# A change to a kernel

A Trainium2 kernel in raw Bass. Each change is traced through the code before it is run; then its result is given, and at the end why.

## The inputs

The reference program's inputs, by name, type and shape:

~~~text
x: float32 [16, 256, 256]
ctx_1024: float32 [16, 256, 256]
g_xattn: float32 [1]
g_ffn: float32 [1]
L0_xattn_W_kv: float32 [512, 256]
L0_xattn_b_kv: float32 [512]
L0_xattn_W_out: float32 [256, 256]
L0_xattn_b_out: float32 [256]
L0_ffn_gate_w: float32 [8, 256]
L0_ffn_w1: float32 [8, 256, 1024]
L0_ffn_w2: float32 [8, 1024, 256]
~~~

## The kernel

This version passes the check below. Parts that the changes do not touch are left out, as marked.

~~~python
from contextlib import ExitStack
import concourse.bass as bass
from concourse import mybir
def flamingo_gated_block_kernel(nc, x, ctx_in, g_xattn, g_ffn, W_kv, b_kv, W_out, b_out, gate_w, w1, w2, out):
    fp32 = mybir.dt.float32
    bf16 = mybir.dt.bfloat16
    f32r = mybir.dt.float32r
    u32 = mybir.dt.uint32
    ALU = mybir.AluOpType
    ACT = mybir.ActivationFunctionType
    AX = mybir.AxisListType
    B, T, D = x.shape
    E, _, F = w1.shape
    P = 128
    H = 16
    DK = D // H
    CAP = 2 * T // E
    G = 4
    BG = B // G
    J = T // P
    TG = BG * J
    DC = D // P
    FC = F // P
    PR = BG // 2
    START, EARLY, LATE, FIRST_ROUTING, ROUTING = (11, 11), (12, 11), (12, 13), (4, 13), (4, 13)
    HR = 8
    HV, HP = max(LATE), H - min(ROUTING)
    EPS = 1e-5
    Q = 4
    FQ = F // Q
    NT = G * TG
    NE = G * E
    LAG = 3
    XB = 6
    N0 = E + LAG
    R0 = BG * E
# ... lines 37 to 42 stand in the diff
    plain = [u for u in range(NT) if u not in AHEAD]
    order = {u: j for j, u in enumerate(plain)}
    routing = lambda s: s % TG == 2 and s > TG
    with_x = lambda t: t < N0 - 2 or routing(t + 1)
    x2_steps = lambda t: 3 * t - sum(with_x(u) for u in range(t))
    heads = lambda t: (START if t == 0 else FIRST_ROUTING if t == N0 - 1 else EARLY if t < N0 - 1 else
                       ROUTING if routing(t) else LATE)
    Sc_count = lambda t: t + 1 + min(t, N0 - 2)
    quarters = lambda s: [divmod(i, Q) for i in range(3 * s + min(s, 2), 3 * s + 3 + min(s + 1, 2))] if s < N0 - 1 else []
    assert 2 * CAP == P and TG == E and BG == 4 and n1 == NE - E - 2
# ... lines 53 to 56 left out
    w1_q = w1.rearrange("e (c p) (q f) -> e q p c f", p=P, q=Q)
    w2_d = w2.rearrange("e (f p) d -> e p f d", p=P)
    w1x_d = nc.dram_tensor("w1_parts", [E * Q, P, 2, DC, FQ], fp32).ap()
    xn_d = [nc.dram_tensor(f"xn_scratch{g}", [TG * P, D], fp32).ap() for g in range(G)]
    es = ExitStack()
    with es:
        def sb(name, shape, dt=fp32):
            return es.enter_context(nc.sbuf_tensor(name, shape, dt))
        def sb_overlaid(first, second):
            with nc.sbuf_tensor(*first) as one:
                pass
            return one, sb(*second)
        def sem(name):
            return es.enter_context(nc.semaphore(name))
        def sems(name, k):
            return [sem(f"{name}{i}") for i in range(k)]
# ... lines 73 to 78 left out
        row_base = sb("row_base", [P, 2, PR])
        wkvT = sb("wkvT", [P, DC, 2 * D])
        woT = sb("woT", [P, DC, D])
        gwT = sb("gwT", [P, DC, E])
        bias_b = sb("bias_b", [3, 3 * D], bf16)
        xt = sb("xt", [P, XB, D])
        ct = sb("ct", [P, 2, D])
        ctT = sb("ctT", [P, DC, P])
# ... lines 87 to 93 stand in the diff
        tree_b = sb("tree_b", [P, HP * DK * 4])
        tree_c = sb("tree_c", [P, HP * DK * 2])
        S = sb("S", [P, H * DK])
        Sc = sb("Sc", [P, H * DK])
        Ex = sb("Ex", [P, H * DK])
        den = sb("den", [P, H])
        co = sb("co", [P, D])
        con = sb("con", [P, D])
        coT = sb("coT", [P, DC, P])
# ... lines 103 to 118 left out
        xnT = sb("xnT", [P, DC, P])
# ... lines 120 to 134 left out
        ids = sb("ids", [P, 2, PR * E], u32)
        gts = sb("gts", [P, 2, PR * E])
        xg = sb("xg", [P, 2, PR, D])
        xin = sb("xin", [P, 2, 2, DC, BG * CAP], f32r)
        hl, hT = sb_overlaid(("hl", [P, 2, FC, BG * CAP], f32r), ("hT", [P, 2, FC, BG * CAP], fp32))
        bias_pc = hT[0:1].rearrange("o a f n -> o (a f n)").bitcast(bf16)[:, 0:9 * D].rearrange("o (k n) -> o k n", k=3)
# ... lines 141 to 159 stand in the diff
        out_bias_scaled = sem("out_bias_scaled")
        setup_t, wkvT_ready, rest_ready = sem("setup_t"), sem("wkvT_ready"), sem("rest_ready")
        bias_rows, bias_step, bias_moved = sem("bias_rows"), sem("bias_step"), sem("bias_moved")
        grec_ready, eps_ready, ve_set, shift_ready = sem("grec_ready"), sem("eps_ready"), sem("ve_set"), sem("shift_ready")
        shift2_ready = sem("shift2_ready")
        x_loaded, c_loaded = sems("x_loaded", XB), sems("c_loaded", 2)
        ca_loaded, caT_psum, caT_ready, kva_psum, kva_ready = (
            sem("ca_loaded"), sem("caT_psum"), sem("caT_ready"), sem("kva_psum"), sem("kva_ready"))
        ctT_psum, ctT_ready, kv_psum, kvs_ready = sem("ctT_psum"), sem("ctT_ready"), sem("kv_psum"), sem("kvs_ready")
        x_step, vex_ready, x2_step, ve_ready, rs_ready = (
            sem("x_step"), sem("vex_ready"), sem("x2_step"), sem("ve_ready"), sem("rs_ready"))
        q_ready, xn_ready = sem("q_ready"), sem("xn_ready")
        prodv_s, prodp_s, tree_s = sem("prodv_s"), sem("prodp_s"), sem("tree_s")
        prods_ready, sums_psum = sem("prods_ready"), sem("sums_psum")
        Sv_done, Sp_done, mx_done, Sc_ready, E_ready, den_done, rden_done = (
            sem("Sv_done"), sem("Sp_done"), sem("mx_done"), sem("Sc_ready"), sem("E_ready"), sem("den_done"), sem("rden_done"))
        cov_done, cop_done, con_ready = sem("cov_done"), sem("cop_done"), sem("con_ready")
        coT_psum, coT_ready, wo_psum, x2_ready = sem("coT_psum"), sem("coT_ready"), sem("wo_psum"), sem("x2_ready")
        x2_stored, xn_stored = sems("x2_stored", 2), sems("xn_stored", 2)
        xnT_psum, xnT_ready, lg_psum, lg_ready = sem("xnT_psum"), sem("xnT_ready"), sem("lg_psum"), sem("lg_ready")
        gstep, gexp_ready, pr_ready, prT_psum, work_ready, found8, round_done, lists_ready = (
            sem("gstep"), sem("gexp_ready"), sem("pr_ready"), sem("prT_psum"), sem("work_ready"), sem("found8"),
            sem("round_done"), sem("lists_ready"))
        route_psum, ids_ready, gts_ready = sem("route_psum"), sem("ids_ready"), sem("gts_ready")
        index_cast, late_moved, earlier_set, gap_made, gap_kept = (
            sem("index_cast"), sem("late_moved"), sem("earlier_set"), sem("gap_made"), sem("gap_kept"))
# ... lines 186 to 195 stand in the diff
        @block.sync
        def _(sp):
            def load_x(t):
                if t >= XB:
                    sp.wait_ge(x2_ready, t - XB + 1)
                sp.dma_start(xt[:, t % XB, :], x_t[t]).then_inc(x_loaded[t % XB], 16)
            def load_c(t):
                if t in AHEAD:
                    return
                j = order[t]
                if j >= 2:
                    sp.wait_ge(ctT_psum, j - 1)
                sp.dma_start(ct[:, j % 2, :], c_t[t]).then_inc(c_loaded[j % 2], 16)
            def store_x2(t):
                sp.wait_ge(x2_ready, t + 1)
                sp.dma_start(o_t[t], x2[:, t % 2, :]).then_inc(x2_stored[t % 2], 16)
            def store_xn(t):
                sp.wait_ge(xn_ready, t + 1)
                sp.dma_start(xn_d[t // TG][P * (t % TG):P * (t % TG) + P, :], xn[:, t % 2, :]).then_inc(xn_stored[t % 2], 16)
# ... lines 215 to 221 stand in the diff
                sp.dma_start(w1raw[:, e % 2, k], w1_q[e, k]).then_inc(raw_loaded[e % 2][k], 16)
# ... lines 223 to 232 stand in the diff
            load_c(0)
            sp.dma_start(gates[:, 0:1], g_xattn.rearrange("(a n) -> a n", a=1).broadcast_to([P, 1])).then_inc(gates_loaded, 16)
            sp.dma_start(gates[:, 1:2], g_ffn.rearrange("(a n) -> a n", a=1).broadcast_to([P, 1])).then_inc(gates_loaded, 16)
            for a in range(DC):
                sp.dma_start(worow[:, a, :], W_out[P * a:P * (a + 1), :]).then_inc(rest_loaded, 16)
            sp.dma_start(gwrow[:, :], gate_w).then_inc(rest_loaded, 16)
            load_x(1)
            load_c(1)
            sp.wait_ge(bias_step, 10)
            for k in range(3):
                sp.dma_start(bias_b[k:k + 1, :], bias_pc[0:1, k, :]).then_inc(bias_moved, 16)
# ... lines 244 to 246 left out
            for e in range(2):
                for k in range(Q):
                    load_raw(e, k)
            for s in range(NT):
# ... lines 251 to 253 left out
                if s == 6:
                    for i, u in enumerate(AHEAD):
                        sp.dma_start(ca[:, i, :], c_t[u]).then_inc(ca_loaded, 16)
                if s == 5 or s == 7:
                    load_w2((s - 5) // 2)
                if s == N0 - 1:
                    for k in range(Q):
                        sp.wait_ge(parts_stored[k], 16 * E)
                        load_w1(0, k)
                if 0 <= n and n + 1 < NE:
                    for k in range(2):
                        load_w1(n + 1, k)
# ... lines 266 to 277 left out
                if 0 <= n and n + 1 < NE:
                    for k in range(2, Q):
                        load_w1(n + 1, k)
                if 0 < s <= NT:
                    store_x2(s - 1)
                if 1 <= n and n + 1 < NE:
                    load_w2(n + 1)
            for k in range(2):
                load_w1(n1, k)
            store_xn(NT - 2)
            store_x2(NT - 1)
            load_w1(n1, 2)
# ... lines 290 to 299 stand in the diff
                sp.wait_ge(done, 16 * NE)
        @block.gpsimd
        def _(pool):
            def share(heads, in0, in1, dst, n_tree, done, root=None):
                full = [P, heads, DK, DK]
                in0, in1 = in0.unsqueeze(1).broadcast_to(full), in1.unsqueeze(2).broadcast_to(full)
                pv = prod_p[:, 0:heads * DK * DK].rearrange("p (h a b) -> p h a b", a=DK, b=DK)
                pool.tensor_tensor(pv, in0, in1, ALU.mult).then_inc(prodp_s, 1)
# ... lines 308 to 310 left out
                src = prod_p[:, 0:heads * DK * DK].rearrange("p (r b) -> p r b", b=DK)
                for k, buf in enumerate((tree_a, tree_b, tree_c)):
                    w = DK >> (k + 1)
                    nxt = buf[:, 0:heads * DK * w].rearrange("p (r b) -> p r b", b=w)
                    pool.tensor_tensor(nxt, src[:, :, 0:w], src[:, :, w:2 * w], ALU.add).then_inc(tree_s, 1)
                    pool.wait_ge(tree_s, 3 * n_tree + k + 1)
                    src = nxt
                pool.tensor_tensor(dst.rearrange("p (r b) -> p r b", b=1), src[:, :, 0:1], src[:, :, 1:2], ALU.add).then_inc(done, 1)
# ... lines 319 to 328 left out
            def kv_rows(t):
                return kva[:, AHEAD.index(t), :] if t in AHEAD else kvs[:, t % 2, :]
            def scores(t):
# ... lines 332 to 335 left out
                pool.wait_ge(kvs_ready, t + 1)
# ... lines 337 to 339 left out
            def values(t):
                hc = heads(t)[1]
                Vv = kv_rows(t)[:, D:2 * D].rearrange("p (d t) -> p d t", t=DK)
                Ev = Ex[:, :].rearrange("p (h t) -> p h t", t=DK)[:, hc:H, :]
                pool.wait_ge(E_ready, t + 1)
                if t > 0:
# ... lines 346 to 353 stand in the diff
                if n >= 2:
                    pool.wait_ge(xt_psum, n - 1)
                for p in range(PR):
                    pool.indirect_dma_start(out=xg[:, n % 2, p, :], out_offset=None, in_=xn_d[g][:, :],
# ... lines 358 to 369 stand in the diff
                                            out_offset=bass.IndirectOffsetOnAxis(ap=ids[:, g % 2, p * E + e:p * E + e + 1], axis=0),
                                            in_=ys[:, n % 2, p, :], in_offset=None, element_offset=g * TG * P * D,
                                            compute_op=ALU.add).then_inc(added[p], 16)
            def rows_in(s):
                m = s - E - 1
                if m >= 0 and m % E != 0 and m < NE:
                    gather(m)
            def first_rows_in(s):
                m = s - E - 2
                if m >= 0 and m % E == 0 and m < NE:
                    gather(m)
            def rows_out(s):
                if 0 <= s - N0 - 2 < NE:
# ... lines 383 to 389 left out
            pool.tensor_scalar(minus_ident[:, :], ident[:, :], -1.0, None, ALU.mult).then_inc(minus_ready, 1)
            for beta in range(2):
                for p in range(PR):
                    ins = pool.memset(row_base[:, beta, p:p + 1], float(T * (2 * p + beta)))
            ins.then_inc(base_ready, 1)
# ... lines 395 to 411 left out
            gather(n1 + 1)
            rsqrt(NT + 3)
            add_rows(n1 - 3)
            add_rows(n1 - 2)
            gather(n1 + 2)
            gather(n1 + 3)
            add_rows(n1 - 1)
            add_rows(n1)
            for n in range(n1 + 4, NE):
                gather(n)
                add_rows(n - 3)
            for n in range(NE - 3, NE):
                add_rows(n)
        @block.vector
        def _(dve):
            def wait_apart(sem, value):
                dve.wait_ge(sem, value)
                dve.memset(spare[:, :], 0.0)
            def products(heads, in0, in1, dst, n, done):
# ... lines 431 to 433 left out
                dve.tensor_tensor(pv, in0, in1, ALU.mult).then_inc(prodv_s, 1)
                dve.wait_ge(prodv_s, n + 1)
                dve.tensor_reduce(dst, prod_v[:, 0:heads * DK * DK].rearrange("p (r b) -> p r b", b=DK), axis=AX.X, op=ALU.add).then_inc(done, 1)
            def summed_products(t, half):
# ... lines 438 to 447 left out
                else:
                    dve.wait_ge(kvs_ready, t + 1)
                dve.tensor_tensor(pv, Kp, qi, ALU.mult).then_inc(prods_ready, 1)
            def residual(t):
# ... lines 452 to 454 left out
                dve.tensor_tensor(x2[:, t % 2, :], S0[:, 0:D], xt[:, t % XB, :], ALU.add).then_inc(x2_ready, 1)
            def tile(t):
# ... lines 457 to 464 left out
                dve.wait_ge(kvs_ready, t + 1)
# ... lines 466 to 482 left out
                if summed(t):
                    dve.wait_ge(mx_done, Sc_count(t) - 1)
                    dve.tensor_tensor(Sd[:, 0:HR], Sm, sum_max[:, :].unsqueeze(2).broadcast_to([P, HR, DK]),
                                      ALU.subtract).then_inc(Sc_ready, 1)
                dve.wait_ge(mx_done, Sc_count(t))
                dve.tensor_tensor(Sd[:, h0:H], Sv[:, h0:H], row_max[:, h0:H].unsqueeze(2).broadcast_to([P, H - h0, DK]),
                                  ALU.subtract).then_inc(Sc_ready, 1)
# ... lines 490 to 496 left out
                dve.tensor_reduce(den[:, :], Ev, axis=AX.X, op=ALU.add).then_inc(den_done, 1)
                products(hc, Vp, Ev[:, 0:hc, :], co[:, 0:hc * DK], 2 * t + 1, cov_done)
                if 0 <= t - N0 + 1:
                    low_tokens(t - N0 + 1)
# ... lines 501 to 505 left out
                dve.wait_ge(cop_done, t + 1)
# ... lines 507 to 509 left out
                dve.tensor_tensor(con[:, :].rearrange("p (h d) -> p h d", d=DK), co[:, :].rearrange("p (h d) -> p h d", d=DK),
                                  row_rec.unsqueeze(2).broadcast_to([P, H, DK]), ALU.mult).then_inc(con_ready, 1)
# ... lines 512 to 514 left out
            def gate_start(g):
# ... lines 516 to 518 left out
                dve.tensor_tensor(v8(lgs), v8(lg), bc(gmx), ALU.subtract).then_inc(gstep, 1)
            def gate_probs(g):
# ... lines 521 to 525 left out
                dve.tensor_tensor(v8(pr), v8(pe_), bc(grec), ALU.mult).then_inc(pr_ready, 1)
# ... lines 527 to 530 left out
            def top_rounds(g, rounds):
                for r in rounds:
                    n = g * (CAP // 8) + r
                    eight = slice(8 * r, 8 * r + 8)
# ... lines 535 to 542 left out
            def lists_out(g):
# ... lines 544 to 548 left out
                dve.tensor_scalar(late_f[:, :], top_f[R0:R2, :], float(P), None, ALU.add).then_inc(late_moved, 1)
# ... lines 550 to 552 left out
                dve.tensor_tensor(id_gap[:, :], top_f[0:R0, :], backward(late_f), ALU.subtract).then_inc(gap_made, 1)
# ... lines 554 to 556 left out
                dve.tensor_tensor(id_gap[:, :], id_gap[:, :], earlier[:, :], ALU.mult).then_inc(gap_kept, 1)
                dve.wait_ge(gap_kept, g + 1)
                dve.tensor_tensor(lists2[:, 0], twice(id_gap[:, :]), twice(backward(late_f)), ALU.add).then_inc(lists_ready, 1)
# ... lines 560 to 563 left out
            def routes(g):
# ... lines 565 to 567 left out
                        dve.wait_ge(done, 16 * E * (g - 1))
                lists = XT[:, T:T + 2 * R0].rearrange("q (v p b e) -> q v p b e", v=2, b=2, e=E)
                for beta in range(2):
                    rows = slice(CAP * beta, CAP * (beta + 1))
                    dve.tensor_tensor(ids[rows, g % 2, :].rearrange("q (p e) -> q p e", e=E), lists[rows, 0, :, beta, :],
                                      row_base[rows, beta, :].unsqueeze(2).broadcast_to([CAP, PR, E]), ALU.add).then_inc(ids_ready, 1)
            def low_tokens(n):
# ... lines 575 to 602 stand in the diff
                src = row[0:1, 0:D].rearrange("o (t d two) -> o two t d", d=DK, two=2)
                hk = H // 2
                dve.tensor_copy(bias_row[0:1, D // 2 * half:D // 2 * (half + 1)].rearrange("o (t d) -> o t d", d=DK), src[:, 0])
                dve.tensor_copy(bias_row[0:1, D:2 * D].rearrange("o (d t) -> o t d", t=H)[:, hk * half:hk * (half + 1), :], src[:, 1]).then_inc(bias_rows, 1)
            def take_wkvT(c):
                dve.wait_ge(setup_t, c + 1)
                src = bank[4 + 2 * c]
# ... lines 610 to 613 left out
            for i, cols in enumerate((slice(0, 2 * D), slice(2 * D, 3 * D))):
                if i == 1:
                    for c in range(DC):
                        take_wkvT(c)
                    dve.wait_ge(out_bias_scaled, 1)
                for k in range(3):
                    dve.tensor_copy(bias_pc[0:1, k, cols], bias_row[0:1, cols]).then_inc(bias_step, 1)
                    dve.wait_ge(bias_step, 5 * i + 2 * k + 1)
                    if k < 2:
                        dve.tensor_tensor(bias_row[0:1, cols], bias_row[0:1, cols], bias_pc[0:1, k, cols], ALU.subtract).then_inc(bias_step, 1)
# ... lines 624 to 629 left out
            residual(NT - 1)
            low_tokens(n1)
            gate_start(gl)
            gate_probs(gl)
            take_probs(gl)
            top_rounds(gl, range(CAP // 16))
            low_tokens(n1 + 1)
# ... lines 637 to 643 stand in the diff
            def copy(dst, src, done):
                act.activation(dst, src, ACT.Copy).then_inc(done, 1)
            def take_caT(i):
                act.wait_ge(caT_psum, i + 1)
                if i >= 2:
                    act.wait_ge(kva_psum, i - 1)
                copy(caT[:, i % 2, :], YB[:, 0:D], caT_ready)
            def take_kva(i):
                act.wait_ge(kva_psum, i + 1)
                copy(kva[:, i, :], HB[i % 2][:, :], kva_ready)
            def take_ctT(t):
                if t in AHEAD:
# ... lines 656 to 658 left out
            def take_kv(t):
                if t in AHEAD:
                    act.wait_ge(kva_ready, NA)
                    act.wait_ge(con_ready, t - 1)
                    copy(KV[t % 2][:, :], kva[:, AHEAD.index(t), :], kvs_ready)
# ... lines 664 to 667 left out
                if t >= 2:
                    act.wait_ge(cop_done, t - 1)
                copy(kvs[:, t % 2, :], KV[t % 2][:, :], kvs_ready)
            def exponentials(t):
                act.wait_ge(Sc_ready, Sc_count(t))
                if t > 0:
                    act.wait_ge(cov_done, t)
                    act.wait_ge(cop_done, t)
                act.activation(Ex[:, :], Sc[:, :], ACT.Exp, scale=DK ** -0.5).then_inc(E_ready, 1)
# ... lines 677 to 679 left out
            def x_stats(t):
                act.wait_ge(x_loaded[t % XB], 16 * (t // XB) + 16)
                act.activation(x_junk[:, :], xt[:, t % XB, :], ACT.Copy, accum_out=x_sum[:, :]).then_inc(x_step, 1)
                act.wait_ge(x_step, 3 * t + 1)
                act.activation(x_mean[:, t % 4:t % 4 + 1], x_sum[:, :], ACT.Copy, scale=-1.0 / D).then_inc(x_step, 1)
# ... lines 685 to 690 left out
                act.activation(ve[:, 0:1], x_square[:, :], ACT.Identity, bias=eps[:, :], scale=1.0 / D).then_inc(vex_ready, 1)
            def x2_stats(t):
                if with_x(t):
# ... lines 694 to 696 left out
                    act.activation(x2[:, t % 2, :], S0[:, 0:D], ACT.Copy, accum_out=x2_sum[:, :]).then_inc(x2_ready, 1)
                    act.wait_ge(x2_ready, t + 1)
                else:
                    act.wait_ge(x2_ready, t + 1)
                    act.activation(x_junk[:, :], x2[:, t % 2, :], ACT.Copy, accum_out=x2_sum[:, :]).then_inc(x2_step, 1)
                    act.wait_ge(x2_step, x2_steps(t + 1) - 2)
                act.activation(x2_mean[:, t % 2:t % 2 + 1], x2_sum[:, :], ACT.Copy, scale=-1.0 / D).then_inc(x2_step, 1)
# ... lines 704 to 708 left out
                act.activation(ve[:, 1:2], x2_square[:, :], ACT.Identity, bias=eps[:, :], scale=1.0 / D).then_inc(ve_ready, 1)
            def make_q(t):
                act.wait_ge(rs_ready, t + 1)
                act.activation(x_shift[:, :], x_mean[:, t % 4:t % 4 + 1], ACT.Copy, scale=rs[:, t % 2, 0:1]).then_inc(shift_ready, 1)
# ... lines 713 to 716 left out
                act.activation(q[:, t % 2, :], xt[:, t % XB, :], ACT.Identity, bias=x_shift[:, :], scale=rs[:, t % 2, 0:1]).then_inc(q_ready, 1)
            def make_xn(t):
                act.wait_ge(rs_ready, t + 5)
                act.activation(x2_shift[:, :], x2_mean[:, t % 2:t % 2 + 1], ACT.Copy, scale=rs[:, t % 2, 1:2]).then_inc(shift2_ready, 1)
# ... lines 721 to 724 left out
                act.activation(xn[:, t % 2, :], x2[:, t % 2, :], ACT.Identity, bias=x2_shift[:, :], scale=rs[:, t % 2, 1:2]).then_inc(xn_ready, 1)
# ... lines 726 to 736 left out
            def take_probs(g):
# ... lines 738 to 740 left out
                copy(work[:, :], XT[0:R2, 0:P], work_ready)
            def take_gates(g):
                act.wait_ge(ids_ready, 2 * (g + 1))
                lists = XT[:, T:T + 2 * R0].rearrange("q (v p b e) -> q v p b e", v=2, b=2, e=E)
                for beta in range(2):
                    rows = slice(CAP * beta, CAP * (beta + 1))
                    act.activation(gts[rows, g % 2, :].rearrange("q (p e) -> q p e", e=E), lists[rows, 1, :, beta, :],
                                   ACT.Copy, scale=tanh_g[rows, 1:2]).then_inc(gts_ready, 1)
            def take_xh(n):
                act.wait_ge(xt_psum, n + 1)
# ... lines 751 to 771 stand in the diff
                    act.wait_ge(parts_stored[k], 16 * e)
                copy(w1s[:, k, 0], w1raw[:, e % 2, k], high_made)
            def take_low(e, k):
                act.wait_ge(low_psum, Q * e + k + 1)
                copy(w1s[:, k, 1], LB[(Q * e + k) % 3][:, :].rearrange("p (c f) -> p c f", c=DC), low_made)
            for a in range(DC):
# ... lines 778 to 788 left out
            act.activation(bias_row[0:1, 2 * D:3 * D], bias_row[0:1, 2 * D:3 * D], ACT.Copy, scale=tanh_g[0:1, 0:1]).then_inc(out_bias_scaled, 1)
# ... lines 790 to 793 left out
            for c in range(DC):
                act.wait_ge(setup_t, DC + c + 1)
                src = bank[5 + 2 * c]
                act.activation(woT[:, c, :], src[:, 0:D], ACT.Copy, scale=tanh_g[:, 0:1])
                act.activation(gwT[:, c, :], src[:, D:D + E], ACT.Copy).then_inc(rest_ready, 1)
# ... lines 799 to 830 left out
            for s in range(N0 - 1, NT):
                n = s - N0
                if routing(s):
# ... lines 834 to 868 left out
                    continue
# ... lines 870 to 891 left out
                elif s + 1 < NT:
# ... lines 893 to 896 left out
            n = n1 - 1
# ... lines 898 to 926 left out
            for n in range(NE - E, NE):
                gelu(n, 0)
                gelu(n, 1)
                if n + 1 < NE:
# ... lines 931 to 934 left out
            take_y(NE - 1)
        @block.tensor
        def _(pe):
            def transposes(dst, src, n):
                for c in range(n):
                    ins = pe.transpose(dst[:, P * c:P * (c + 1)], src[:, P * c:P * (c + 1)], ident[:, :])
                return ins
            def ctx_transposes(t):
                if t in AHEAD:
# ... lines 944 to 949 left out
                elif t > N0:
                    pe.wait_ge(x2_ready, t - 2)
                transposes(S0, ct[:, j % 2, :], DC).then_inc(ctT_psum, 1)
            def ahead_transposes(i):
# ... lines 954 to 956 left out
                transposes(YB, ca[:, i, :], DC).then_inc(caT_psum, 1)
            def ahead_kv(i):
# ... lines 959 to 961 left out
                for c in range(DC):
                    pe.matmul(HB[i % 2][:, :], caT[:, i % 2, P * c:P * (c + 1)], wkvT[:, c, :], start=(c == 0), stop=False)
                pe.matmul(HB[i % 2][:, :], ones_b[:, :], bias_b[:, 0:2 * D], start=False, stop=True).then_inc(kva_psum, 1)
            def project_kv(t):
                if t in AHEAD:
# ... lines 967 to 970 left out
                elif t >= 2:
                    pe.wait_ge(cov_done, t - 1)
                if t < 2:
# ... lines 974 to 976 left out
                    for c in range(DC):
                        pe.wait_ge(wkvT_ready, 2 * c + 2)
                        ins = pe.matmul(KV[t][:, :], ctT[:, c, :], wkvT[:, c, :], start=False, stop=(c == DC - 1))
                    ins.then_inc(kv_psum, 1)
                    return
                for c in range(DC):
# ... lines 983 to 986 left out
            def co_transposes(t):
# ... lines 988 to 990 left out
                transposes(S1, con[:, :], DC).then_inc(coT_psum, 1)
            def project_out(t):
# ... lines 993 to 999 left out
                for c in range(DC):
                    pe.matmul(S0[:, 0:D], coT[:, c, :], woT[:, c, :], start=(c == 0 and not with_x(t)), stop=False)
                pe.matmul(S0[:, 0:D], ones_b[:, :], bias_b[:, 2 * D:3 * D], start=False, stop=True).then_inc(wo_psum, 1)
            def xn_transposes(t):
# ... lines 1004 to 1006 left out
                transposes(S1, xn[:, t % 2, :], DC).then_inc(xnT_psum, 1)
            def logits(t):
                pe.wait_ge(xnT_ready, t + 1)
                for c in range(DC):
                    ins = pe.matmul(S1[:, D:D + E], xnT[:, c, :], gwT[:, c, :], start=(c == 0), stop=(c == DC - 1))
                ins.then_inc(lg_psum, 1)
            def prob_transposes(g):
                pe.wait_ge(pr_ready, g + 1)
                pe.wait_ge(xin_ready, E * g if g < gl else n1 + 1)
                pe.transpose(XT[0:R2, 0:P], pr[:, :, :, :].rearrange("p j b e -> p (j b e)"), ident[:, :]).then_inc(prT_psum, 1)
            def route_columns(g):
                pe.wait_ge(lists_ready, 2 * (g + 1))
                pe.wait_ge(xin_ready, E * g)
                for v in range(2):
                    ins = pe.matmul(XT[:, T + R0 * v:T + R0 * (v + 1)], lists2[:, v].rearrange("r b s -> r (b s)"),
                                    ident[0:R0, 0:R0], start=True, stop=True)
                ins.then_inc(route_psum, 1)
            def token_transposes(n):
                if n >= 1:
                    pe.wait_ge(xin_ready, n)
                if n % E == 0:
                    pe.wait_ge(gts_ready, 2 * (n // E + 1))
                if n == NE - E - 1:
                    pe.wait_ge(work_ready, G)
                for p in range(PR):
                    pe.wait_ge(xg_loaded[n % 2][p], 16 * (n // 2 + 1))
                    for c in range(DC):
# ... lines 1034 to 1040 stand in the diff
                    pe.wait_ge(kva_ready, NA)
                if 4 * n + k >= 2:
                    pe.wait_ge(h_ready, 4 * n + k - 1)
# ... lines 1044 to 1074 stand in the diff
                i = Q * e + k
                if i >= 3:
                    pe.wait_ge(low_made, i - 2)
                pe.matmul(LB[i % 3][:, :], ident[:, :], w1raw[:, e % 2, k].rearrange("p c f -> p (c f)"), start=True, stop=False)
                pe.matmul(LB[i % 3][:, :], minus_ident[:, :], w1s[:, k, 0].rearrange("p c f -> p (c f)"),
                          start=False, stop=True).then_inc(low_psum, 1)
            def score_sums(t):
# ... lines 1082 to 1084 left out
                for d in range(DK):
                    ins = pe.matmul(SP, ident[:, :], prod_s[:, HR * DK * d:HR * DK * (d + 1)], start=(d == 0), stop=(d == DK - 1))
                ins.then_inc(sums_psum, 1)
            def warm_up(n):
                for _ in range(n):
                    pe.transpose(XT[:, 0:P], ident[:, :], ident[:, :])
# ... lines 1091 to 1095 left out
            for c in range(DC):
                for a in range(4):
                    ins = pe.transpose(bank[4 + 2 * c][:, P * a:P * (a + 1)], wrow[:, a, P * c:P * (c + 1)], ident[:, :])
                ins.then_inc(setup_t, 1)
            project_kv(0)
            pe.wait_ge(rest_loaded, 3 * 16)
            for c in range(DC):
                cols = slice(P * c, P * (c + 1))
                for a in range(2):
                    pe.transpose(bank[5 + 2 * c][:, P * a:P * (a + 1)], worow[:, a, cols], ident[:, :])
                pe.transpose(bank[5 + 2 * c][:, D:D + E], gwrow[:, cols], ident[0:E, 0:E]).then_inc(setup_t, 1)
            ctx_transposes(1)
            pe.wait_ge(rest_ready, DC)
# ... lines 1109 to 1126 left out
            pe.wait_ge(low_made, Q * E)
            for s in range(N0 - 1, NT):
# ... lines 1129 to 1140 left out
                if not routing(s):
                    token_transposes(n + 1)
                if n >= 1:
                    outputs(n - 1, 0)
# ... lines 1145 to 1158 left out
                if n >= 1:
                    outputs(n - 1, 1)
# ... lines 1161 to 1163 left out
                if routing(s):
                    token_transposes(n + 1)
                if n < 0:
                    ahead_kv(3)
            n = n1 - 1
# ... lines 1169 to 1171 left out
            token_transposes(n + 1)
# ... lines 1173 to 1176 left out
            outputs(n - 1, 0)
            xn_transposes(NT - 1)
            logits(NT - 1)
            outputs(n - 1, 1)
# ... lines 1181 to 1183 left out
            hidden(n + 1, 1)
            token_transposes(n + 2)
            outputs(n, 0)
            outputs(n, 1)
            hidden(n + 1, 2)
            hidden(n + 1, 3)
# ... lines 1190 to 1200 stand in the diff
                if n + 1 < NE:
                    token_transposes(n + 1)
                outputs(n - 1, 0)
                hidden(n, 2)
                hidden(n, 3)
                outputs(n - 1, 1)
            outputs(NE - 1, 0)
            outputs(NE - 1, 1)
# ... lines 1209 to 1229 left out
~~~

## The check

Each version is built for the chip and then run in the instruction-level simulator with its race detector on. The run must end, and the outputs must be finite and agree with the reference within bounds. A version can fail by a data race, a semaphore race, a deadlock, NaN or inf, wrong values, a read of memory that it has not written, or a refusal by the build. The simulator fills memory that was never written with NaN and refuses most reads of bytes that still belong to an earlier tile. The race detector takes semaphore waits and drains, with what follows from them, as order. Queue order serves between TensorE's matmuls and transposes, except in the row-tile case below; on another engine it does not order a compute instruction's write after an earlier compute instruction's read, whatever the distance. It also counts as data races, when nothing orders them, two engines on one PSUM bank and 32-partition quadrant, reads included; two matmuls from different row tiles of one tiling mode into one bank and quadrant; and two Pool instructions in which different Q7 cores both read or both write the same 16 partitions, the cores being counted from each operand's start partition. A wait on an engine's compute instruction covers its earlier compute instructions. Most reads of SBUF or PSUM bytes last written under another tensor's name are refused, padding included.

## Change 1, to the kernel above

~~~diff
--- before.py
+++ after.py
@@ -37,6 +37,12 @@
     R2 = J * R0
     n1 = NT - N0 + 1
     gl = G - 1
+    n2 = NE - E
+    RING = Q + 3
+    expert = lambda n: n % E if n < n2 else NE - 1 - n
+    turn = lambda n, k: Q * (n - n2 - 1) + k
+    w2_slot = lambda n: n % 2 if n < n2 else (n + 1) % 2
+    split_turn = lambda n: n - n1 if n < n2 else n - n1 - 1
     summed = lambda t: 0 < t < N0 - 1
     AHEAD = (14, 16, 23, 30)
     NA = len(AHEAD)
@@ -87,7 +93,7 @@
         q = sb("q", [P, 2, D])
         kvs = sb("kvs", [P, 2, 2 * D])
         hp1, prod_v = sb_overlaid(("hp1", [P, HV * DK * DK], f32r), ("prod_v", [P, HV * DK * DK], fp32))
-        prod_p = sb("prod_p", [P, HP * DK * DK])
+        w1_more, prod_p = sb_overlaid(("w1_more", [P, RING - Q, 2, DC, FQ], fp32), ("prod_p", [P, HP * DK * DK], fp32))
         wrow = prod_v[:, 0:4 * D].rearrange("p (a c) -> p a c", c=D)
         bias_row = prod_v[0:1, 6 * D:9 * D]
         tree_a = sb("tree_a", [P, HP * DK * 8])
@@ -141,19 +147,23 @@
         w1in, w1s = sb_overlaid(("w1in", [P, Q, 2, DC, FQ], fp32), ("w1s", [P, Q, 2, DC, FQ], f32r))
         w2l, w2s = sb_overlaid(("w2l", [P, 2, FC, D], f32r), ("w2s", [P, 2, FC, D], fp32))
         w2h1, w1raw = sb_overlaid(("w2h1", [P, 2, FC, D], f32r), ("w1raw", [P, 2, Q, DC, FQ], fp32))
-        w2h0, ahead = sb_overlaid(("w2h0", [P, FC, D], f32r), ("ahead", [P, FC, D], fp32))
+        ahead = sb("ahead", [P, FC, D])
         ca, caT = ahead[:, 0:NA, :], ahead[:, NA:NA + 2, :]
         kva = w1raw[:, :, :, :, :].rearrange("p a q c f -> p (a q) (c f)")
-        w2h = [w2h0[:, :, :], w2h1[:, 0]]
+        w2_room = [w2s[:, 0], w1raw[:, :, :, :, :].rearrange("p a q c f -> p (a q c f)")[:, FC * D:2 * FC * D].rearrange("p (f d) -> p f d", d=D)]
+        w2_parts = [w2l, w2h1]
+        w2lo, w2hi = [w2l[:, 0], w2h1[:, 1]], [w2l[:, 1], w2h1[:, 0]]
         hp0, prod_s = sb_overlaid(("hp0", [P, FC, BG * CAP], f32r), ("prod_s", [P, DK * HR * DK], fp32))
         worow = prod_s[:, 0:2 * D].rearrange("p (a c) -> p a c", c=D)
         gwrow = prod_s[0:E, 2 * D:3 * D]
         hh = [hp0[:, :, :], hp1[:, 0:FC * BG * CAP].rearrange("p (f n) -> p f n", f=FC)]
         ys = sb("ys", [P, 2, PR, D])
+        w1_quarter = lambda i: w1_more[:, i % RING] if i % RING < RING - Q else w1in[:, i % RING - (RING - Q)]
         bank = [es.enter_context(nc.psum_tensor(f"bank{i}", [P, 512], fp32)) for i in range(8)]
         KV, S0, S1, HB, YB, XT = bank[0:2], bank[2], bank[3], bank[4:6], bank[6], bank[7]
         LB = HB + [XT]
         SP = YB[:, 0:HR * DK]
+        y_bank = lambda n, p: bank[2 * (n % 2) + p]
         rest_loaded = sem("rest_loaded")
         setup_loaded, setup_b, gates_loaded, gates_tanh = sem("setup_loaded"), sem("setup_b"), sem("gates_loaded"), sem("gates_tanh")
         ident_ready, consts_ready, base_ready = sem("ident_ready"), sem("consts_ready"), sem("base_ready")
@@ -186,10 +196,11 @@
         xg_loaded, xt_psum, xh_ready, xin_ready = (
             [sems("xg_even", 2), sems("xg_odd", 2)], sem("xt_psum"), sem("xh_ready"), sem("xin_ready"))
         w2h_ready, w2l_ready, hh_ready, hl_ready = sem("w2h_ready"), sem("w2l_ready"), sem("hh_ready"), sem("hl_ready")
-        w1_loaded, w2_loaded = sems("w1_loaded", Q), sems("w2_loaded", 2)
+        w1_loaded, w2_loaded, ring_loaded = sems("w1_loaded", Q), sems("w2_loaded", 2), sems("ring_loaded", RING)
         raw_loaded, high_made, low_psum, low_made, parts_stored = (
             [sems("raw_even", Q), sems("raw_odd", Q)], sem("high_made"), sem("low_psum"), sem("low_made"), sems("parts_stored", Q))
         minus_ready = sem("minus_ready")
+        y_half, y_last = sem("y_half"), sem("y_last")
         h_psum, h_ready, y_psum, y_ready = sem("h_psum"), sem("h_ready"), sem("y_psum"), sem("y_ready")
         added = sems("added", PR)
         block = es.enter_context(nc.Block())
@@ -215,7 +226,7 @@
             def load_w1(n, k):
                 if n > 0:
                     sp.wait_ge(h_psum, Q * (n - 1) + k + 1)
-                sp.dma_start(w1in[:, k], w1x_d[Q * (n % E) + k]).then_inc(w1_loaded[k], 16)
+                sp.dma_start(w1in[:, k], w1x_d[Q * expert(n) + k]).then_inc(w1_loaded[k], 16)
             def load_raw(e, k):
                 if e > 1:
                     sp.wait_ge(low_psum, Q * (e - 2) + k + 1)
@@ -223,10 +234,24 @@
             def store_parts(e, k):
                 sp.wait_ge(low_made, Q * e + k + 1)
                 sp.dma_start(w1x_d[Q * e + k], w1s[:, k].bitcast(fp32)).then_inc(parts_stored[k], 16)
+            def load_w1_ring(n, k):
+                i = turn(n, k)
+                if i < RING - Q:
+                    sp.wait_ge(cop_done, NT)
+                else:
+                    sp.wait_ge(h_psum, Q * (n2 + 1) + i - RING + 1)
+                sp.dma_start(w1_quarter(i), w1x_d[Q * expert(n) + k]).then_inc(ring_loaded[i % RING], 16)
             def load_w2(n):
-                if n >= 2:
-                    sp.wait_ge(y_psum, 2 * (n - 1))
-                sp.dma_start(w2s[:, n % 2, :, :], w2_d[n % E]).then_inc(w2_loaded[n % 2], 16)
+                if n < n1 + 1:
+                    if n >= 2:
+                        sp.wait_ge(y_psum, 2 * (n - 1))
+                    sp.dma_start(w2s[:, n % 2, :, :], w2_d[n % E]).then_inc(w2_loaded[n % 2], 16)
+                    return
+                if n == n1 + 1:
+                    sp.wait_ge(kvs_ready, max(AHEAD) + 1)
+                else:
+                    sp.wait_ge(y_psum, 2 * (n - 2 if n == n2 + 1 else n - 1))
+                sp.dma_start(w2_room[w2_slot(n)], w2_d[expert(n)]).then_inc(w2_loaded[w2_slot(n)], 16)
             sp.dma_start(con[0:1, 0:D], b_kv.rearrange("(o a n) -> o a n", o=1, a=2)[:, 0, :]).then_inc(setup_b, 16)
             sp.dma_start(co[0:1, 0:D], b_kv.rearrange("(o a n) -> o a n", o=1, a=2)[:, 1, :]).then_inc(setup_b, 16)
             sp.dma_start(bias_row[0:1, 2 * D:3 * D], b_out.rearrange("(o n) -> o n", o=1)).then_inc(setup_b, 16)
@@ -290,10 +315,19 @@
             store_xn(NT - 1)
             load_w1(n1, 3)
             load_w2(n1)
-            for n in range(n1 + 1, NE):
+            load_w2(n1 + 1)
+            for k in range(Q):
+                load_w1(n1 + 1, k)
+            for k in range(RING - Q):
+                load_w1_ring(n2 + 1, k)
+            load_w2(n2 + 1)
+            for n in range(n2, NE):
                 for k in range(Q):
-                    load_w1(n, k)
-                load_w2(n)
+                    i = Q * (n - n2) + k + RING - Q
+                    if i < Q * (E - 1):
+                        load_w1_ring(n2 + 1 + i // Q, i % Q)
+                if n > n2 and n + 1 < NE:
+                    load_w2(n + 1)
             for stored in x2_stored + xn_stored:
                 sp.wait_ge(stored, 16 * NT // 2)
             for done in added:
@@ -346,8 +380,8 @@
                     pool.wait_ge(con_ready, t)
                 share(H - hc, Vv, Ev, co[:, hc * DK:H * DK], 2 * t + 1, cop_done)
             def gather(n):
-                g, e = n // E, n % E
-                if e == 0:
+                g, e = n // E, expert(n)
+                if n % E == 0:
                     pool.wait_ge(ids_ready, 2 * (g + 1))
                     for stored in xn_stored:
                         pool.wait_ge(stored, 16 * (TG // 2) * (g + 1))
@@ -358,12 +392,15 @@
                                             in_offset=bass.IndirectOffsetOnAxis(ap=ids[:, g % 2, p * E + e:p * E + e + 1], axis=0)
                                             ).then_inc(xg_loaded[n % 2][p], 16)
             def add_rows(n):
-                g, e = n // E, n % E
-                if e == 0:
+                g, e = n // E, expert(n)
+                if n % E == 0:
                     for stored in x2_stored:
                         pool.wait_ge(stored, 16 * (TG // 2) * (g + 1))
                 for p in range(PR):
-                    pool.wait_ge(y_ready, 2 * n + p + 1)
+                    if (n, p) == (NE - 1, 1):
+                        pool.wait_ge(y_last, 1)
+                    else:
+                        pool.wait_ge(y_ready, 2 * n + p + 1)
                     if n > 0:
                         pool.wait_ge(added[p], 16 * n)
                     pool.indirect_dma_start(out=out_rows[:, :],
@@ -575,28 +612,57 @@
                 dve.wait_ge(xh_ready, n + 1)
                 dve.tensor_tensor(xin[:, n % 2, 1].rearrange("p c n -> p (c n)"), XT[:, :],
                                   xin[:, n % 2, 0].rearrange("p c n -> p (c n)").bitcast(fp32), ALU.subtract).then_inc(xin_ready, 1)
-            def split_w2(n):
-                dve.wait_ge(w2_loaded[n % 2], 16 * (n // 2) + 16)
-                if n >= NE - E + 2:
-                    dve.wait_ge(y_psum, 2 * (n - 1))
-                for k in range(2):
+            def split_w2(n, halves=(0, 1)):
+                m, v = split_turn(n), w2_slot(n)
+                raw = w2_room[v]
+                if halves[0] == 0:
+                    dve.wait_ge(w2_loaded[v], 16 * (n1 // 2 + 1 + max(0, n - n1 - 1) // 2))
+                    if n == n1:
+                        dve.wait_ge(y_psum, 2 * n)
+                for k in halves:
                     fs = slice(FC // 2 * k, FC // 2 * (k + 1))
-                    dve.tensor_copy(w2h[n % 2][:, fs, :], w2s[:, n % 2, fs, :]).then_inc(w2h_ready, 1)
-                    dve.wait_ge(w2h_ready, 2 * (n - NE + E) + k + 1)
-                    dve.tensor_tensor(w2l[:, n % 2, fs, :], w2s[:, n % 2, fs, :], w2h[n % 2][:, fs, :].bitcast(fp32), ALU.subtract).then_inc(w2l_ready, 1)
+                    dve.tensor_copy(w2hi[v][:, fs, :], raw[:, fs, :]).then_inc(w2h_ready, 1)
+                    dve.wait_ge(w2h_ready, 2 * m + k + 1)
+                    dve.tensor_tensor(w2lo[v][:, fs, :], raw[:, fs, :], w2hi[v][:, fs, :].bitcast(fp32), ALU.subtract).then_inc(w2l_ready, 1)
+            def low_hidden(n, k):
+                fs = slice(FC // Q * k, FC // Q * (k + 1))
+                dve.wait_ge(h_ready, Q * n + k + 1)
+                dve.tensor_tensor(hl[:, n % 2, fs, :], hT[:, n % 2, fs, :], hh[n % 2][:, fs, :].bitcast(fp32), ALU.subtract).then_inc(hl_ready, 1)
+            def add_halves(n):
+                g, e = n // E, expert(n)
+                for p in range(PR):
+                    if (n, p) == (NE - 1, 1):
+                        return
+                    dve.wait_ge(y_half, 2 * (n - n1) + p + 1)
+                    col = gts[:, g % 2, p * E + e:p * E + e + 1]
+                    dve.scalar_tensor_tensor(ys[:, n % 2, p, :], y_bank(n, p)[:, D:2 * D], col, ys[:, n % 2, p, :],
+                                             op0=ALU.mult, op1=ALU.add).then_inc(y_ready, 1)
             def split_experts():
-                n0 = NE - E
-                for n in range(n0, NE):
-                    for k in range(Q):
-                        if k == 2:
-                            if n + 1 < NE:
-                                low_tokens(n + 1)
-                            split_w2(n)
-                        fs = slice(FC // Q * k, FC // Q * (k + 1))
-                        dve.wait_ge(h_ready, Q * n + k + 1)
-                        dve.tensor_copy(hh[n % 2][:, fs, :], hT[:, n % 2, fs, :]).then_inc(hh_ready, 1)
-                        dve.wait_ge(hh_ready, Q * (n - n0) + k + 1)
-                        dve.tensor_tensor(hl[:, n % 2, fs, :], hT[:, n % 2, fs, :], hh[n % 2][:, fs, :].bitcast(fp32), ALU.subtract).then_inc(hl_ready, 1)
+                split_w2(n1, (0,))
+                low_hidden(n1, 0)
+                low_hidden(n1, 1)
+                split_w2(n1, (1,))
+                low_hidden(n1, 2)
+                low_hidden(n1, 3)
+                low_tokens(n2)
+                split_w2(n1 + 1)
+                low_hidden(n1 + 1, 0)
+                low_hidden(n1 + 1, 1)
+                low_hidden(n1 + 1, 2)
+                low_hidden(n1 + 1, 3)
+                low_tokens(n2 + 1)
+                add_halves(n1)
+                for n in range(n2, NE):
+                    low_hidden(n, 0)
+                    low_hidden(n, 1)
+                    if n2 < n and n + 1 < NE:
+                        low_tokens(n + 1)
+                    if n > n2:
+                        split_w2(n)
+                    low_hidden(n, 2)
+                    low_hidden(n, 3)
+                    add_halves(n - 1)
+                add_halves(NE - 1)
             dve.memset(ones_b[:, :], 1.0).then_inc(consts_ready, 1)
             dve.wait_ge(setup_b, 3 * 16)
             for half, row in enumerate((con, co)):
@@ -637,7 +703,6 @@
             top_rounds(gl, range(CAP // 16, CAP // 8))
             lists_out(gl)
             routes(gl)
-            low_tokens(NE - E)
             split_experts()
         @block.scalar
         def _(act):
@@ -751,21 +816,23 @@
                 copy(xin[:, n % 2, 0].rearrange("p c n -> p (c n)"), XT[:, :], xh_ready)
             def gelu(n, k):
                 act.wait_ge(h_psum, Q * n + k + 1)
+                if n >= n1:
+                    act.activation(hh[n % 2][:, 2 * k:2 * k + 2, :].rearrange("p f n -> p (f n)"), HB[k % 2][:, :], ACT.Gelu).then_inc(hh_ready, 1)
                 act.activation(hT[:, n % 2, 2 * k:2 * k + 2, :].rearrange("p f n -> p (f n)"), HB[k % 2][:, :], ACT.Gelu).then_inc(h_ready, 1)
             def take_y(n):
-                g, e = n // E, n % E
+                g, e = n // E, expert(n)
                 if n < NE - 1:
                     act.wait_ge(y_psum, 2 * n + 2)
-                if e == 0:
+                if n % E == 0:
                     act.wait_ge(gts_ready, 2 * (g + 1))
                 for p in range(PR):
                     if n == NE - 1:
                         act.wait_ge(y_psum, 2 * n + p + 1)
                     if n >= 2:
                         act.wait_ge(added[p], 16 * (n - 1))
-                    y = XT[:, 0:D] if (n, p) == (NE - 1, 1) else YB[:, D * p:D * (p + 1)]
-                    act.activation(ys[:, n % 2, p, :], y, ACT.Copy,
-                                   scale=gts[:, g % 2, p * E + e:p * E + e + 1]).then_inc(y_ready, 1)
+                    y = YB[:, D * p:D * (p + 1)] if n < n1 else y_bank(n, p)[:, 0:D]
+                    act.activation(ys[:, n % 2, p, :], y, ACT.Copy, scale=gts[:, g % 2, p * E + e:p * E + e + 1]
+                                   ).then_inc(y_ready if n < n1 else y_last if (n, p) == (NE - 1, 1) else y_half, 1)
             def make_high(e, k):
                 act.wait_ge(raw_loaded[e % 2][k], 16 * (e // 2 + 1))
                 if e > 0:
@@ -1034,7 +1101,13 @@
                         ins = pe.transpose(XT[:, D * c + P * p:D * c + P * (p + 1)], xg[:, n % 2, p, P * c:P * (c + 1)], ident[:, :])
                 ins.then_inc(xt_psum, 1)
             def hidden(n, k):
-                pe.wait_ge(w1_loaded[k], 16 * (n + 1))
+                if n <= n2:
+                    pe.wait_ge(w1_loaded[k], 16 * (min(n, n2 - 1) + 1))
+                    w1q = w1in[:, k]
+                else:
+                    i = turn(n, k)
+                    pe.wait_ge(ring_loaded[i % RING], 16 * (i // RING + 1))
+                    w1q = w1_quarter(i)
                 if k == 0:
                     pe.wait_ge(xin_ready, n + 1)
                 if 4 * n + k < 2:
@@ -1044,31 +1117,37 @@
                 terms = [(c, w, x_) for c in range(DC) for w, x_ in ((0, 0), (0, 1), (1, 0))]
                 for f in range(2):
                     for m, (c, w, x_) in enumerate(terms):
-                        ins = pe.matmul(HB[k % 2][:, D * f:D * (f + 1)], w1in[:, k, w, c, P * f:P * (f + 1)].bitcast(f32r),
+                        ins = pe.matmul(HB[k % 2][:, D * f:D * (f + 1)], w1q[:, w, c, P * f:P * (f + 1)].bitcast(f32r),
                                         xin[:, n % 2, x_, c, :], start=(m == 0), stop=(m == len(terms) - 1))
                 ins.then_inc(h_psum, 1)
             def outputs(n, p):
-                last = n >= NE - E
-                m = n - (NE - E)
+                cols = slice(P * p, P * (p + 1))
                 if p == 0:
-                    if not last:
+                    if n < n1:
                         pe.wait_ge(w2_loaded[n % 2], 16 * (n // 2) + 16)
                         pe.wait_ge(h_ready, 4 * n + 4)
-                    if n > 0:
+                    if n > n1 + 1:
+                        pe.wait_ge(y_ready, 2 * (n - 1))
+                    elif 0 < n < n1:
                         pe.wait_ge(y_ready, 2 * n)
-                cols = slice(P * p, P * (p + 1))
-                dst = XT[:, 0:D] if (n, p) == (NE - 1, 1) else YB[:, D * p:D * (p + 1)]
+                if n < n1:
+                    for f in range(FC):
+                        ins = pe.matmul(YB[:, D * p:D * (p + 1)], hT[:, n % 2, f, cols], w2s[:, n % 2, f, :], start=(f == 0), stop=(f == FC - 1))
+                    ins.then_inc(y_psum, 1)
+                    return
+                m, v = n - n1, w2_slot(n)
+                y, whole = y_bank(n, p), (n, p) != (NE - 1, 1)
                 for f in range(FC):
-                    if not last:
-                        ins = pe.matmul(dst, hT[:, n % 2, f, cols], w2s[:, n % 2, f, :], start=(f == 0), stop=(f == FC - 1))
-                        continue
                     if p == 0 and f % (FC // 2) == 0:
-                        pe.wait_ge(w2l_ready, 2 * m + f // (FC // 2) + 1)
+                        pe.wait_ge(w2l_ready, 2 * split_turn(n) + f // (FC // 2) + 1)
                     if p == 0 and f % (FC // Q) == 0:
                         pe.wait_ge(hl_ready, Q * m + f // (FC // Q) + 1)
-                    pe.matmul(dst, hh[n % 2][:, f, cols], w2h[n % 2][:, f, :], start=(f == 0), stop=False)
-                    pe.matmul(dst, hh[n % 2][:, f, cols], w2l[:, n % 2, f, :], start=False, stop=False)
-                    ins = pe.matmul(dst, hl[:, n % 2, f, cols], w2h[n % 2][:, f, :], start=False, stop=(f == FC - 1))
+                    if whole:
+                        pe.matmul(y[:, :], hh[n % 2][:, f, cols], w2_parts[v][:, :, f, :], start=(f == 0), stop=False)
+                    else:
+                        pe.matmul(y[:, 0:D], hh[n % 2][:, f, cols], w2hi[v][:, f, :], start=(f == 0), stop=False)
+                        pe.matmul(y[:, 0:D], hh[n % 2][:, f, cols], w2lo[v][:, f, :], start=False, stop=False)
+                    ins = pe.matmul(y[:, 0:D], hl[:, n % 2, f, cols], w2hi[v][:, f, :], start=False, stop=(f == FC - 1))
                 ins.then_inc(y_psum, 1)
             def low_part(e, k):
                 pe.wait_ge(high_made, Q * e + k + 1)
@@ -1190,11 +1269,11 @@
             route_columns(gl)
             hidden(n + 2, 0)
             hidden(n + 2, 1)
-            outputs(n + 1, 0)
-            outputs(n + 1, 1)
-            token_transposes(n + 3)
             hidden(n + 2, 2)
             hidden(n + 2, 3)
+            outputs(n + 1, 0)
+            token_transposes(n + 3)
+            outputs(n + 1, 1)
             for n in range(NE - E, NE):
                 hidden(n, 0)
                 hidden(n, 1)
~~~

### Trace

1. Hunks in order.
 - Constants: `n2`, `RING`, `expert`, `turn`, `w2_slot`, `split_turn`.
 - SBUF: `w1_more` laid under `prod_p`; `w2h0` removed; `w2_room`, `w2lo`, `w2hi`, `w2_parts`, `w1_quarter`; PSUM: `y_bank`.
 - Semaphores: `ring_loaded`, `y_half`, `y_last`.
 - SP: `load_w1`, `load_w1_ring`, `load_w2`, and the tail loads.
 - Pool: `gather`, `add_rows`. Vector: `split_w2`, `low_hidden`, `add_halves`, `split_experts`.
 - Scalar: a second Gelu into `hh`; `take_y`. Tensor: `hidden`, `outputs`, tail order.

2. Sizes. `2 * CAP == P`, `TG == E` and `AHEAD` reaching 30 fit E=8, T=256, NT=NE=32, N0=11, n1=22, n2=24. With D=256: DC=2, DK=16, FC=8, Q=4, FQ=256. `w1_more` is 3·2·2·256·4 = 12288 B. `prod_p` is 12·256·4 = 12288 B. `ahead` keeps its 8192 B. SBUF does not grow.

3. Experts. `expert(23)`=7 and `expert(24)`=31-24=7, then 6 down to 0 at n=31. Thus 24 shares the weights of 23. Gather, gate column and scatter all use `expert(n)`. Slots: 22→0, 23→1, 24→1, 25→0, 26→1, up to 31→0. `split_turn`: 0, 1, 1, 2, ... 8. Consistent.

4. W1 ring. `load_w1` runs for n=0..23, so `w1_loaded[k]` ends at 16·24. `hidden(24,k)` asks `min(24,23)+1` = 24 and rereads `w1in`. Turn 3 uses `w1in[:, 0]` and waits h_psum 100+3-6=97, which is `hidden(24,0)`. Turn 7 uses `w1_more[:, 0]` and waits 101, which is `hidden(25,0)`, the reader of turn 0. Turn 27 waits 121, `hidden(30,0)`, the reader of turn 20. `ring_loaded[i % 7]` wants 16·(i//7+1), with one load in flight per semaphore.
 Turns 0..2 overwrite `prod_p` after `cop_done` NT; that increment is the last instruction of `values(31)` and covers the tree reads. Every `w1_more` read follows a DMA under that name.

5. W2 rooms. Slot 0: raw `w2s[:,0]`, lo in place in `w2l[:,0]`, hi in `w2l[:,1]`, the bytes of `w2s[:,1]`. Does `split_w2(22)` overwrite weights that `outputs(21)` reads? `dve.wait_ge(y_psum, 2 * n)` =44 is the end of `outputs(21,1)`.
 Slot 1: raw is elements 2048..4095 of `w1raw`, lo in place in `w2h1[:,1]`, hi in `w2h1[:,0]`. `kva` uses indices 0..3 of eight 512-element rows, the first half only. The load of 23 therefore misses it, and hi is written after the Vector tiles have waited `cop_done` 32. Each matmul operand is last written as `w2l` or `w2h1`, and each raw read as `w2s` or `w1raw`.

6. W2 counts and reuse. The `split_w2` thresholds in loads: n=22 12 (even 0..22), n=23 12 (eleven odd plus 23), n=25 13, n=26 13, n=31 16. All match. Load 25 waits y_psum 46, the end of `outputs(22)`; load 26 waits 50, the end of `outputs(24)`, the second user; load 27 waits 52. Inside the split, `w2h_ready` separates the copy that reads raw from the in-place subtraction.

7. `hh` written by Scalar. `hp0` covers `prod_s`, whose PE readers precede `hidden(22)`. `hp1` covers `prod_v`, which Vector uses through tile 31; `gelu(23,0)` waits for `hidden(23,0)`, issued after `route_columns(gl)`, which waits for lists Vector makes after its tiles. The second Gelu carries `h_ready`, and a wait on it covers the earlier `hh` write. `gelu(24)` overwrites what `outputs(22)` read; `hidden(24,0)` follows it on PE. In the loop `outputs(n-2,1)` precedes `hidden(n,0)`. `hl` lies in place over `hT`, and gelu rewrites it as `hT`. Safe.

8. PSUM. n=22 uses banks 0,1 and n=23 banks 2,3. Earlier Vector accesses of KV and S0 are covered by `w2l_ready`, and Scalar's last KV copy through `kvs_ready`, awaited in each tile. Reuse: `outputs(24,0)` waits y_ready 46, the end of `add_halves(22)`. Scalar reads columns 0..255 and Vector reads 256..511 of one bank, ordered by `y_half`. For n=31, p=0 and p=1 sit in different banks.

9. Arithmetic in `outputs`. The 512-column matmul puts hh times both W2 parts in the two halves; its f=0 start sets all columns, so the hl·hi matmul accumulates in the first half. Slot 0 gives (hh·lo+hl·hi) and hh·hi; slot 1 gives (hh·hi+hl·hi) and hh·lo. `add_halves` sums both, scaled. (31,1) puts all three terms in 256 columns. Columns 256..511 see no `stop=True` of their own; the Trainium skill's PSUM page says that flag has no observable effect on hardware.
 Operands: the moving operand is [128,2,256], 512 elements, into a [128,512] output. Element counts agree; the rank difference is not settled by the Trainium skill. `scalar_tensor_tensor` has one PSUM tensor input, within the page's rule.

10. Counts at the end. `y_ready`: 44 from Scalar, then two per n from Vector. The first Vector increment follows `y_half`, after Scalar's 44th, so the two incrementers are ordered. `y_half` reaches 18+1=19, the threshold of (31,0). `add_rows(31,0)` wants 63 = 44+18+1; (31,1) uses `y_last`.

11. Deadlock walk. PE: `hidden(23,0..3)`, `outputs(22,0)`, tt(24), `outputs(22,1)`. `outputs(22,0)` needs w2l_ready 2 and hl_ready 4, both before Vector's `low_tokens(24)`. That needs tt(24), which needs gts_ready 8 from `take_gates(3)`. Scalar lines 898 to 926 are left out, so whether it precedes `take_y(22)` is not visible; that remains a residual risk.
 Next, tt(25) comes before `outputs(23,0)`, so `low_tokens(25)` can finish ahead of `add_halves(22)`. Pool issues `gather(25)` before `add_rows(22)`. `outputs(24,0)` then gets y_ready 46.

12. Middle trip n=26: PE runs `hidden(26,0)` and `(26,1)` on turns 4 and 5, tt(27), then `outputs(25,0)`, which needs y_ready 48 (`add_halves(23)`), w2l 6 and hl 16. All come from Vector's passes 24 and 25. SP loads turns 11..14, then W2 27 after `outputs(25,1)`; `hidden(26,3)` needs only turn 7. `gather(27)` precedes `add_rows(24)`. No cycle. Last trip: turn 27 is loaded in SP pass 30, and W2 31 after `outputs(29)`.

13. Forecast: no fault in the printed lines. The riskiest new access is `w2hi[0]` over `w2s[:,1]`, closed by `dve.wait_ge(y_psum, 2 * n)`. What remains is the unseen Scalar tail and the operand rank in the wide matmul. A pass is expected.

Verdict before the run: it passes the check (chance of passing: 77 in 100).

### Result

The version passed the check.

## Why change 1 passed

A near version failed with a semaphore race:

~~~text
SemaphoreRace: Activation (I-5934) increments semaphore 231:y_ready from 63 to 64 and is not ordered after Pool (I-2198)'s wait for it >= 61, which can be met by DVE (I-3721) (incremented it to 61) and also by this update: on hardware the wait may pass after either.
~~~

From that version to this one:

~~~diff
--- before.py
+++ after.py
@@ -201,5 +201,5 @@
             [sems("raw_even", Q), sems("raw_odd", Q)], sem("high_made"), sem("low_psum"), sem("low_made"), sems("parts_stored", Q))
         minus_ready = sem("minus_ready")
-        y_half = sem("y_half")
+        y_half, y_last = sem("y_half"), sem("y_last")
         h_psum, h_ready, y_psum, y_ready = sem("h_psum"), sem("h_ready"), sem("y_psum"), sem("y_ready")
         added = sems("added", PR)
@@ -398,5 +398,8 @@
                         pool.wait_ge(stored, 16 * (TG // 2) * (g + 1))
                 for p in range(PR):
-                    pool.wait_ge(y_ready, 2 * n + p + 1)
+                    if (n, p) == (NE - 1, 1):
+                        pool.wait_ge(y_last, 1)
+                    else:
+                        pool.wait_ge(y_ready, 2 * n + p + 1)
                     if n > 0:
                         pool.wait_ge(added[p], 16 * n)
@@ -830,5 +833,5 @@
                     y = YB[:, D * p:D * (p + 1)] if n < n1 else y_bank(n, p)[:, 0:D]
                     act.activation(ys[:, n % 2, p, :], y, ACT.Copy, scale=gts[:, g % 2, p * E + e:p * E + e + 1]
-                                   ).then_inc(y_ready if n < n1 or (n, p) == (NE - 1, 1) else y_half, 1)
+                                   ).then_inc(y_ready if n < n1 else y_last if (n, p) == (NE - 1, 1) else y_half, 1)
             def make_high(e, k):
                 act.wait_ge(raw_loaded[e % 2][k], 16 * (e // 2 + 1))
~~~

The easiest place to break is `y_ready`, now fed by two engines. Scalar makes increments 1 to 44, for n below 22. Vector makes 45 to 63 in `add_halves`, each after a `y_half` that follows Scalar's 44th. So every threshold is met by one engine's ordered increments.

The exception is (31,1), where `add_halves` returns and Scalar alone finishes `ys`. In the near version that copy raised `y_ready`, giving the 63 to 64 of the message. Pool's wait for 61 is `2 * n + p + 1` at (30,0). Before that copy, Scalar has waited for `y_psum` 64 and `added[1]` 480, which reaches only `add_rows(29)`. PE's `outputs(31, 0)` needs `y_ready` 60 and `hl_ready` 40; Vector's `low_hidden(31, 3)` precedes `add_halves(30)`. Nothing therefore puts Scalar's increment after Vector's 61st or Pool's wait. It could stand in for the 61st, and Pool could scatter `ys` for n=30 before its second half is added (not run).

The rule comes from the message, for a wait like Pool's for `y_ready` 61: no second update that is ordered neither after the wait nor after the increments it counts may also meet that wait. `y_last`, with `pool.wait_ge(y_last, 1)`, gives that copy its own semaphore, and `y_ready` ends at 63.

The trace in hindsight. The forecast was right. Step 10 decided it: 44 + 18 + 1 = 63, Scalar's 44 ordered before Vector through `y_half`, and (31,1) on `y_last`. It did not say what would fail if that copy shared `y_ready`, and step 13 ranked `w2hi[0]` as riskier.

Steps 8 and 11 rest partly on left-out Scalar lines. The pass settles, for the simulator and build, the place of `take_gates(3)` and the rank of the wide matmul's operand; it settles nothing about a chip.

To carry over. When a change makes a second engine increment an existing semaphore, check for each pending wait that the new increment cannot stand in for the increments meant to meet it, as it cannot when it is ordered after the wait or after those increments; a matching final count is not enough.
